# A change to a kernel

A Trainium2 kernel in raw Bass. Each change is traced through the code before it is run; then its result is given, and at the end why.

## The inputs

The reference program's inputs, by name, type and shape:

~~~text
L0_attn_x: float32 [8, 512, 128]
L0_attn_Wq_amp: float32 [128, 128]
L0_attn_Wk_amp: float32 [128, 128]
L0_attn_Wq_phi: float32 [128, 128]
L0_attn_Wk_phi: float32 [128, 128]
L0_attn_Wv: float32 [128, 128]
L0_attn_Wo: float32 [128, 128]
L0_attn_score_log_scale: float32 [16]
L0_ffn_Wqkv: float32 [384, 128]
L0_ffn_bqkv: float32 [384]
L0_ffn_Wo: float32 [128, 128]
L0_ffn_bo: float32 [128]
L0_ffn_g1: float32 [128]
L0_ffn_be1: float32 [128]
L0_ffn_g2: float32 [128]
L0_ffn_be2: float32 [128]
L0_ffn_Wg: float32 [8, 128]
L0_ffn_W1: float32 [8, 128, 512]
L0_ffn_b1: float32 [8, 512]
L0_ffn_W2: float32 [8, 512, 128]
L0_ffn_b2: float32 [8, 128]
L1_attn_Wq: float32 [128, 128]
L1_attn_bq: float32 [128]
L1_attn_Wk: float32 [128, 128]
L1_attn_bk: float32 [128]
L1_attn_Wv: float32 [128, 128]
L1_attn_bv: float32 [128]
L1_attn_Wo: float32 [128, 128]
L1_attn_bo: float32 [128]
L1_ffn_gate_w: float32 [8, 128]
L1_ffn_w1: float32 [8, 128, 352]
L1_ffn_w2: float32 [8, 352, 128]
L1_ffn_w3: float32 [8, 128, 352]
~~~

## The kernel

This version passes the check below. Parts that the changes do not touch are left out, as marked.

~~~python
from contextlib import ExitStack
import numpy as np
import concourse.bass as bass
from concourse import mybir
F32 = mybir.dt.float32
BF16 = mybir.dt.bfloat16
F16 = mybir.dt.float16
I32 = mybir.dt.int32
U32 = mybir.dt.uint32
ALU = mybir.AluOpType
ACT = mybir.ActivationFunctionType
X_AXIS = mybir.AxisListType.X
P = 128
B, S, D = 8, 512, 128
T = B * S
NT = T // P
NH = 16
HD = D // NH
MH = 4
MD = D // MH
E = 8
DF = 512
HID = 352
QT = S // P
GH = 4
# ... lines 26 to 28 left out
POS = P // B
# ... lines 30 to 36 left out
STACK_T = (F16, BF16)
KR = 48
SCALE0 = 256.0
SHIFT = (2.0 ** -14, 1.0)
(W_QA, W_KA, W_QP, W_KP, W_V0, W_O0, W_MQ, W_MK, W_MV, W_MO, W_Q1, W_K1, W_V1, W_O1) = range(14)
C_MQ, C_MK, C_Q1, C_K1, C_LS, C_PIH, C_EPS = range(7)
R_MV, R_MO, R_G1, R_BE1, R_G2, R_BE2, R_V1, R_O1 = range(8)
# ... lines 44 to 46 left out
    def __init__(self, sem, per=1, by=1):
        self.sem, self.per, self.by = sem, per, by
    def after(self, unit, k=0):
        return (n_of(unit) * self.per + k + 1) * self.by
    def done(self, unit):
        return (n_of(unit) + 1) * self.per * self.by
# ... lines 53 to 55 left out
    def __init__(self, turn, phase, cycle=2):
        self.turn, self.phase, self.cycle = turn, phase, cycle
# ... lines 58 to 79 left out
    def past(self, k):
        return not isinstance(self.turn, int) or self.n >= k
def in_steps(eng, units, depth, step, cycle=2, first=4):
    turns = (units - first) // cycle
    for t in range(first):
        step(Unit(t // cycle, t % cycle, cycle))
    with eng.Fori(0, turns) as i:
        for phase in range(cycle):
            step(Unit(i + first // cycle, phase, cycle))
    for t in range(first + cycle * turns, units + depth - 1):
        step(Unit(t // cycle, t % cycle, cycle))
def active(t, k, units):
    return not isinstance(t.turn, int) or 0 <= t.n - k < units
def wide(row):
    return row.unsqueeze(1).broadcast_to([P, QT, D])
def phase_resources(nc, ctx, phase):
    def sb(name, shape, dtype=F32):
        return ctx.enter_context(nc.sbuf_tensor(f"{phase}_{name}", shape, dtype))
# ... lines 98 to 111 left out
    def signal(name, per=1, by=1):
        sem = ctx.enter_context(nc.semaphore(f"{phase}_{name}"))
        numbers.append(sem.num)
        return Signal(sem, per, by)
    return sb, banks, signal
def setup(nc, k):
    with ExitStack() as ctx:
        sb, banks, signal = phase_resources(nc, ctx, "setup")
# ... lines 120 to 137 left out
        def _(sp):
# ... lines 139 to 142 left out
            rows = [k.arg["L0_ffn_bqkv"][2 * D:3 * D], k.arg["L0_ffn_bo"], k.arg["L0_ffn_g1"], k.arg["L0_ffn_be1"], k.arg["L0_ffn_g2"],
# ... lines 144 to 166 left out
        def _(pool):
# ... lines 168 to 183 left out
            pool.tensor_copy(k.identb[:, :], k.ident[:, :]).then_inc(ident_ready.sem, 1)
# ... lines 185 to 195 left out
            for n, m in enumerate(range(-(B - 1), B)):
                pool.wait_ge(base_set.sem, 16 + n)
                pool.affine_select(out=k.batch_mask[:, :], in_=k.batch_mask[:, :], compare_op=ALU.not_equal,
                                   fill=0.0, base=-POS * m, pattern=[[-1, P]], channel_multiplier=1)\
# ... lines 200 to 206 left out
        def _(pe):
            pe.wait_ge(ident_ready.sem, 1)
            for n in range(14):
                pe.wait_ge(raw_in[n].sem, 16)
                pe.transpose(turned_ps[:, n // 4, n % 4 * D:(n % 4 + 1) * D], wraw[:, n, :], k.ident[:, :])\
# ... lines 212 to 214 left out
            pe.transpose(turned_ps[:, 3, 256:256 + E], graw[:, 0, :], k.ident[0:E, 0:E])
            pe.transpose(turned_ps[:, 3, 256 + E:256 + 2 * E], graw[:, 1, :], k.ident[0:E, 0:E])\
              .then_inc(turned.sem, 1)
        @block.vector
        def _(dve):
            dve.memset(k.col[:, C_LS:C_LS + 1], float(np.log(SCALE0))).then_inc(scale_ready.sem, 1)
            dve.wait_ge(scale_exp.sem, 1)
            dve.tensor_scalar(k.hscale[:, :], k.hscale[:, :], float(HD) ** -0.5 * SCALE0 ** -2, None, ALU.mult)\
               .then_inc(scale_ready.sem, 1)
            dve.wait_ge(scale_ready.sem, 2)
def ln_stats(dve, src, stats, mv, stats_done, mv_done, unit, src_ready=None):
    if src_ready:
        dve.wait_ge(src_ready.sem, src_ready.done(unit))
    for j in range(QT):
        dve.bn_stats(stats[:, j, 0:6], src[:, j, :]).then_inc(stats_done.sem, 1)
    dve.wait_ge(stats_done.sem, stats_done.done(unit))
    dve.tensor_copy(stats[:, 0, 6:7], stats[:, 0, 0:1])
    for j in range(QT):
        dve.bn_aggr(mv[:, j, :], stats[:, j, 0:6]).then_inc(mv_done.sem, 1)
def ln_rstd(pool, k, mv, var_eps, rstd, mv_done, eps_done, rstd_done, unit):
    pool.wait_ge(mv_done.sem, mv_done.done(unit))
    pool.tensor_tensor(var_eps[:, :], mv[:, :, 1], k.ln_eps[:, :], ALU.add).then_inc(eps_done.sem, 1)
    pool.wait_ge(eps_done.sem, eps_done.done(unit))
    pool.tensor_tensor(rstd[:, :], var_eps[:, :], k.half[:, :], ALU.pow).then_inc(rstd_done.sem, 1)
def ln_apply(dve, dst, src, mv, rstd, rstd_done, xn_done, unit):
    dve.wait_ge(rstd_done.sem, rstd_done.done(unit))
    for j in range(QT):
        dve.tensor_scalar(dst[:, j, :], src[:, j, :], mv[:, j, 0:1], rstd[:, j:j + 1], ALU.subtract, ALU.mult)\
           .then_inc(xn_done.sem, 1)
def mix0(nc, k):
    UNITS = T // (QT * P)
    with ExitStack() as ctx:
# ... lines 247 to 263 stand in the diff
        y = sb("y", [P, 2, QT, D])
        yT = sb("yT", [P, QT * P])
        stats_a, stats_c = sb("stats_a", [P, QT, 7]), sb("stats_c", [P, QT, 7])
# ... lines 267 to 334 stand in the diff
                    .then_inc(res_g_done.sem, 1)
# ... lines 336 to 408 stand in the diff
                    pe.wait_ge(pT_ready.sem, pT_ready.done(u + 2))
# ... lines 410 to 569 stand in the diff
        c, t = divmod(n, NT)
        src = k.y[:, t, :] if layer == 0 else k.scaled[:, c, t, :]
        done = k.scattered[layer][n % 4]
        if n >= 4:
            pool.wait_ge(done.sem, n // 4 * 16)
        pool.indirect_dma_start(dst, bass.IndirectOffsetOnAxis(ap=k.rank_row[:, n:n + 1], axis=0), src, None)\
            .then_inc(done.sem, 16)
def norm1(nc, k):
    with ExitStack() as ctx:
        sb, banks, signal = phase_resources(nc, ctx, "norm1")
        z_tile = sb("z_tile", [P, 4, QT, D])
        xn = sb("xn", [P, 2, QT, D])
        xnT = sb("xnT", [P, 2, QT * P])
        stats, mv = sb("stats", [P, QT, 7]), sb("mv", [P, 2, QT, 2])
        var_eps, rstd = sb("var_eps", [P, 2, QT]), sb("rstd", [P, 2, QT])
        ps = banks("ps", 4)
        z_in = [signal(f"z_in{i}", by=16) for i in range(4)]
        summed, sum_kept = signal("summed"), signal("sum_kept")
        stats_done, mv_done, eps_done, rstd_done = signal("stats_done", QT), signal("mv_done", QT), signal("eps_done"), signal("rstd_done")
        xn_done, xn_kept, turned, turned_ready = signal("xn_done", QT), signal("xn_kept"), signal("turned"), signal("turned_ready")
        logits_ps, logits_done = signal("logits_ps"), signal("logits_done")
        block = ctx.enter_context(nc.Block())
        def here(u):
            return bass.ds(u.n * QT, QT)
        @block.sync
        def _(sp):
            def step(t):
                if t.past(4):
                    sp.wait_ge(xn_done.sem, xn_done.done(t - 4))
                    sp.wait_ge(sum_kept.sem, sum_kept.done(t - 4))
                sp.dma_start(z_tile[:, t.phase, :, :], k.z[bass.ds(t.n, 1), :, :].rearrange("b (j p) d -> p (b j) d", p=P))\
                  .then_inc(z_in[t.phase].sem, 16)
            in_steps(sp, B, 1, step, 4)
        @block.vector
        def _(dve):
            def step(t):
                if active(t, 0, B):
                    x_tile = z_tile[:, t.phase, :, :]
                    dve.wait_ge(z_in[t.phase].sem, (t.turn + 1) * 16)
                    dve.tensor_tensor(x_tile, x_tile, k.x_sum[:, here(t), :], ALU.add).then_inc(summed.sem, 1)
                    ln_stats(dve, x_tile, stats, mv[:, t.par, :, :], stats_done, mv_done, t, summed)
                if active(t, 1, B):
# ... lines 612 to 615 left out
                    ln_apply(dve, xn[:, u.par, :, :], z_tile[:, u.phase, :, :], mv[:, u.par, :, :], rstd[:, u.par, :],
                             rstd_done, xn_done, u)
                if active(t, 2, B):
                    u = t - 2
                    dve.wait_ge(logits_ps.sem, logits_ps.done(u))
                    dve.tensor_copy(k.logits[:, here(u), :], ps[:, 2 + u.par, 0:QT * E].rearrange("p (j e) -> p j e", j=QT))\
                       .then_inc(logits_done.sem, 1)
# ... lines 623 to 625 left out
            def step(t):
                ln_rstd(pool, k, mv[:, t.par, :, :], var_eps[:, t.par, :], rstd[:, t.par, :], mv_done, eps_done, rstd_done, t)
            in_steps(pool, B, 1, step, 4)
        @block.scalar
        def _(act):
            def step(t):
                act.wait_ge(summed.sem, summed.done(t))
                act.copy(k.x_sum[:, here(t), :], z_tile[:, t.phase, :, :]).then_inc(sum_kept.sem, 1)
                act.wait_ge(xn_done.sem, xn_done.done(t))
                act.copy(k.y[:, here(t), :], xn[:, t.par, :, :]).then_inc(xn_kept.sem, 1)
                act.wait_ge(turned.sem, turned.done(t))
                if t.past(2):
                    act.wait_ge(logits_ps.sem, logits_ps.done(t - 2))
                act.copy(xnT[:, t.par, :], ps[:, t.par, :]).then_inc(turned_ready.sem, 1)
# ... lines 640 to 660 left out
def prepare(nc, k, layer):
    COMP = 2 - layer
# ... lines 663 to 665 left out
    SPLIT = 3 if layer == 0 else 1
    DEPTH = SPLIT + 1
    FIRST = 6 if layer == 0 else 4
    with ExitStack() as ctx:
        sb, banks, signal = phase_resources(nc, ctx, f"prepare{layer}")
        x_tile = sb("x_tile", [P, 2, QT, D]) if layer == 0 else None
        xn = sb("xn", [P, 2, QT, D])
        xnT = sb("xnT", [P, QT * P])
        stats, mv = sb("stats", [P, QT, 7]), sb("mv", [P, QT, 2])
        var_eps, rstd = sb("var_eps", [P, QT]), sb("rstd", [P, QT])
# ... lines 676 to 678 left out
        if layer == 0:
            turn = sb("turn", [P, 2, S])
# ... lines 681 to 685 left out
        ps = banks("prep_ps", 7)
        XV, AMP, PHI, MS = 0, 1, 3, 5
        x_in = [signal(f"x_in{i}", by=16) for i in range(2)]
        stats_done, mv_done, eps_done, rstd_done = signal("stats_done", QT), signal("mv_done", QT), signal("eps_done"), signal("rstd_done")
        xn_done = signal("xn_done", QT if layer == 0 else 1)
        x_turned, xT_ready = signal("x_turned"), signal("xT_ready")
        projected, v_proj, v_ready = signal("projected"), signal("v_proj"), signal("v_ready")
# ... lines 693 to 715 left out
            def step(t):
                if layer == 0 and active(t, 0, B):
                    load(t)
                if active(t, DEPTH, B):
                    store(t - DEPTH)
# ... lines 721 to 874 left out
            def normalise(u):
                dve.wait_ge(inv_done.sem, inv_done.done(u))
                if u.past(1):
                    dve.wait_ge(vals_done.sem, vals_done.done(u - 1))
                dve.tensor_tensor(amp_n[:, :, :], amp[:, u.par, :, :], inv[:, :, :], ALU.mult).then_inc(amp_n_done.sem, 1)
# ... lines 880 to 944 left out
def route(nc, k, layer):
    COPIES = layer + 1
    W = COPIES * NT
# ... lines 948 to 950 left out
        sb, banks, signal = phase_resources(nc, ctx, f"route{layer}")
# ... lines 952 to 959 left out
        keep = sb("keep", [P, E, W])
# ... lines 961 to 971 left out
        probs = sb("probs", [P, NT, E])
        denom = sb("denom", [P, NT])
        share = sb("share", [P, COPIES, NT])
        ps = banks("route_ps", 2)
# ... lines 976 to 1063 left out
def experts(nc, k, layer):
# ... lines 1065 to 1067 left out
    src, dst = ((k.sorted0, k.done0), (k.sorted1, k.done1))[layer]
    LOADS = 5
    RING = 4
    with ExitStack() as ctx:
        sb, banks, signal = phase_resources(nc, ctx, f"experts{layer}")
        rows = sb("rows", [P, RING, 2, D])
# ... lines 1074 to 1081 left out
        ps = banks("experts_ps", 8)
        TURN, OUT = 0, 7
# ... lines 1084 to 1089 left out
        DEPTH = 3
# ... lines 1091 to 1123 left out
            def step(t):
                if active(t, 0, TL):
                    load(t)
                if active(t, 5, TL):
                    store(t - 5)
# ... lines 1129 to 1223 left out
            def step(t):
                if active(t, 1, TL):
                    into_hidden(t - 1)
                if active(t, 0, TL):
                    turn(t)
                if active(t, 2, TL):
                    out_of_hidden(t - 2)
# ... lines 1231 to 1235 left out
def attend(nc, k, layer):
    UNITS = B * NG
    RING = 4
    HP = GH // 2
    KM = KR + 2
    MCH, SCH = 5, 5
    stacks = ((k.q_stack, k.k_stack), (k.q_stack1, k.k_stack1))[layer]
    w_o = (W_O0, W_O1)[layer]
    half_t, shift = STACK_T[layer], SHIFT[layer]
    ident_half = (k.identh, k.identb)[layer]
    with ExitStack() as ctx:
        sb, banks, signal = phase_resources(nc, ctx, f"attend{layer}")
# ... lines 1248 to 1250 left out
        neg_max = sb("neg_max", [P, 2, 2, HP, QT])
        max_parts = sb("max_parts", [P, 2, 2, 2, HP * QT], half_t)
        maxT = sb("maxT", [2 * GH * QT, 2, P], half_t)
        probs = sb("probs", [P, 2, 2 * SCH, S])
# ... lines 1255 to 1259 left out
        x_tile = sb("x_tile", [P, 2, QT, D]) if layer == 0 else None
        ps = banks("attend_ps", 8)
        MAXB, PROB, MIX, TURN = 0, 4, 6, 7
# ... lines 1263 to 1266 left out
        scored, maxed = signal("scored", 2 * MCH), signal("maxed", MCH)
# ... lines 1268 to 1270 left out
        prob_ps, exped, masked = signal("prob_ps", 2 * SCH), signal("exped", 2 * SCH), signal("masked", QT)
        mixed, mixT_ready, mix_turned, inv_done, context_done = (signal(x) for x in ("mixed", "mixT_ready", "mix_turned", "inv_done", "context_done"))
        context_turned, contextT_ready, projected, added = (signal(x) for x in ("context_turned", "contextT_ready", "projected", "added"))
        x_in = [signal(f"x_in{i}", by=16) for i in range(2)]
# ... lines 1275 to 1284 left out
        DEPTH = 6
# ... lines 1286 to 1638 left out
    k.arg, k.out = dict(zip(names, args)), out
# ... lines 1640 to 1642 left out
        def sb(name, shape, dtype=F32):
            return ctx.enter_context(nc.sbuf_tensor(name, shape, dtype))
        k.x_flat = k.arg["L0_attn_x"]
# ... lines 1646 to 1650 left out
        k.wT = sb("wT", [P, 14, D])
        k.gateT = sb("gateT", [P, 2, E])
        k.row = sb("row", [P, 8, D])
        k.col = sb("col", [P, 7])
        k.hscale = sb("hscale", [P, NH])
        k.ident, k.identb = sb("ident", [P, P]), sb("identb", [P, P], BF16)
        k.identh, k.stairs = sb("identh", [P, P], F16), sb("stairs", [P, 2 * P], BF16)
        k.batch_mask = sb("batch_mask", [P, P], BF16)
        k.before, k.ones, k.head_mean = sb("before", [P, P]), sb("ones", [P, P]), sb("head_mean", [P, P])
        k.half, k.ln_eps = sb("half", [P, QT]), sb("ln_eps", [P, QT])
        k.counted_i, k.counted = sb("counted_i", [P, 64], I32), sb("counted", [P, 64])
        k.logits = sb("logits", [P, NT, E])
# ... lines 1663 to 1669 left out
        for phase in phases or PHASES:
# ... lines 1671 to 1696 left out
~~~

## The check

Each version is built for the chip and then run in the instruction-level simulator with its race detector on. The run must end, and the outputs must be finite and agree with the reference within bounds. A version can fail by a data race, a semaphore race, a deadlock, NaN or inf, wrong values, a read of memory that it has not written, or a refusal by the build. The simulator fills memory that was never written with NaN and refuses most reads of bytes that still belong to an earlier tile.

## Change 1, to the kernel above

~~~diff
--- before.py
+++ after.py
@@ -247,17 +247,22 @@
         sb, banks, signal = phase_resources(nc, ctx, "mix0")
         zeros = sb("zeros", [P, ROWS * D // P])
         x_tile = sb("x_tile", [P, 2, QT, D])
-        xn = sb("xn", [P, 2, QT, D])
+        xn = sb("xn", [P, 4, QT, D])
         xnT = sb("xnT", [P, QT * P])
         qT = sb("qT", [P, 2, QT * P])
-        k_heads = sb("k_heads", [P, 2, QT, MH, P])
-        v = sb("v", [P, 2, QT, D])
-        probs = sb("probs", [P, 2, MH, P])
+        kT = sb("kT", [P, 2, QT * P])
+        v = sb("v", [P, 4, QT, D])
+        score = sb("score", [P, 2, QT, MH, B])
+        top = sb("top", [P, QT * MH])
+        sums = sb("sums", [P, QT * MH])
+        same = sb("same", [P, P])
+        probs = sb("probs", [P, QT, MH, P])
         probsT = sb("probsT", [P, 2, MH, P])
-        neg_max = sb("neg_max", [P, 2, MH])
-        sums = sb("sums", [P, 2, MH])
-        rsums = sb("rsums", [P, 2, MH])
         mixedT = sb("mixedT", [P, QT * P])
+        v_bias, v_bias_wide = sb("v_bias", [P, 1]), sb("v_bias_wide", [P, P])
+        bias_row, bias_left = sb("bias_row", [P, D]), sb("bias_left", [P, D])
+        bias_split = sb("bias_split", [P, 3, D], BF16)
+        bias_parts, ones_b = sb("bias_parts", [96, D], BF16), sb("ones_b", [96, P], BF16)
         res = sb("res", [P, 2, QT, D])
         res_n = sb("res_n", [P, QT, D])
         res_g = sb("res_g", [P, QT, D])
@@ -267,68 +272,71 @@
         mv_a, mv_c = sb("mv_a", [P, QT, 2]), sb("mv_c", [P, QT, 2])
         ve_a, ve_c = sb("ve_a", [P, QT]), sb("ve_c", [P, QT])
         rstd_a, rstd_c = sb("rstd_a", [P, QT]), sb("rstd_c", [P, QT])
+        shift_a, shift_c = sb("shift_a", [P, QT]), sb("shift_c", [P, QT])
         ps = banks("mix_ps", 8)
-        XV, Q, K_, SC, PT, MX, OUT = 0, 1, 2, 3, 5, 6, 7
+        XQ, KV, SC, PT, MO = 0, 1, 2, 6, 7
         x_in = [signal(f"x_in{i}", B, 16) for i in range(2)]
-        heads_zero = signal("heads_zero")
+        v_bias_in = signal("v_bias_in", by=16)
+        same_set, bias_set = signal("same_set"), signal("bias_set")
+        bias_wide, bias_ps, bias_step, bias_rows = signal("bias_wide"), signal("bias_ps"), signal("bias_step"), signal("bias_rows", 3)
         zero_set, zero_out = signal("zero_set"), signal("zero_out", by=16)
         stats_a_done, mv_a_done = signal("stats_a_done", QT), signal("mv_a_done", QT)
-        eps_a_done, rstd_a_done = signal("eps_a_done"), signal("rstd_a_done")
+        eps_a_done, rstd_a_done, shift_a_done = signal("eps_a_done"), signal("rstd_a_done"), signal("shift_a_done")
         xn_done = signal("xn_done", QT)
         x_turned, xT_ready = signal("x_turned"), signal("xT_ready")
         q_proj, k_proj, v_proj = signal("q_proj"), signal("k_proj"), signal("v_proj")
-        q_ready, v_ready = signal("q_ready"), signal("v_ready")
-        k_ready_act, k_ready_dve = signal("k_ready_act", 2), signal("k_ready_dve", 2)
-        scored, maxed = signal("scored", QT), signal("maxed", QT)
-        exped, sums_inv, normed = signal("exped", QT * MH), signal("sums_inv", QT), signal("normed", QT)
-        p_turned, pT_ready, mixed = signal("p_turned", QT), signal("pT_ready", QT), signal("mixed", QT)
-        mixT_ready, projected, res_done, res_bias = (signal(x) for x in ("mixT_ready", "projected", "res_done", "res_bias"))
+        q_ready, k_ready, v_ready = signal("q_ready"), signal("k_ready"), signal("v_ready")
+        scored, score_kept = signal("scored"), signal("score_kept", MH)
+        topped, lowered, exped, summed, sums_inv, normed = (signal(x) for x in ("topped", "lowered", "exped", "summed", "sums_inv", "normed"))
+        spread, p_turned, pT_ready, mixed = signal("spread", QT), signal("p_turned", QT), signal("pT_ready", QT), signal("mixed", QT)
+        mixT_ready, projected, res_done = (signal(x) for x in ("mixT_ready", "projected", "res_done"))
         stats_c_done, mv_c_done = signal("stats_c_done", QT), signal("mv_c_done", QT)
-        eps_c_done, rstd_c_done = signal("eps_c_done"), signal("rstd_c_done")
+        eps_c_done, rstd_c_done, shift_c_done = signal("eps_c_done"), signal("rstd_c_done"), signal("shift_c_done")
         res_n_done, res_g_done, y_ready = signal("res_n_done", QT), signal("res_g_done"), signal("y_ready")
         y_kept = [signal(f"y_kept{i}", 1, 16) for i in range(2)]
         y_turned, yT_ready, logits_ps, logits_done = (signal(x) for x in ("y_turned", "yT_ready", "logits_ps", "logits_done"))
-        DEPTH = 4
+        DEPTH = 6
+        steps = [Unit(t // 4, t % 4, 4) for t in range(UNITS + DEPTH - 1)]
         block = ctx.enter_context(nc.Block())
+        def columns(j):
+            return slice(j * P, (j + 1) * P)
         @block.sync
         def _(sp):
             def load(u):
                 if u.past(2):
                     sp.wait_ge(xn_done.sem, xn_done.done(u - 2))
                 for b in range(B):
-                    src = k.x_flat[b, bass.ds(u.n * (QT * POS), QT * POS), :]
+                    src = k.x_flat[b, u.n * (QT * POS):(u.n + 1) * (QT * POS), :]
                     sp.dma_start(x_tile[b * POS:(b + 1) * POS, u.par, :, :],
                                  src.rearrange("(j s) d -> s j d", j=QT)).then_inc(x_in[u.par].sem, 16)
             def keep(u):
                 sp.wait_ge(y_ready.sem, y_ready.done(u))
-                sp.dma_start(k.y[:, bass.ds(u.n * QT, QT), :], y[:, u.par, :, :]).then_inc(y_kept[u.par].sem, 16)
+                sp.dma_start(k.y[:, u.n * QT:(u.n + 1) * QT, :], y[:, u.par, :, :]).then_inc(y_kept[u.par].sem, 16)
             fills = [(dst, a, min(8, TILES[layer] - a)) for layer, dst in enumerate((k.sorted0, k.sorted1))
                      for a in range(0, TILES[layer], 8)]
             def fill(dst, a, m):
                 sp.dma_start(dst[a * ROWS:(a + m) * ROWS, :].rearrange("(a p r) d -> p a (r d)", a=m, p=P),
                              zeros[:, :].unsqueeze(1).broadcast_to([P, m, ROWS * D // P])).then_inc(zero_out.sem, 16)
-            def step(t):
+            for t in steps:
                 if active(t, 0, UNITS):
                     load(t)
-                if isinstance(t.turn, int) and 1 <= t.n < 4:
+                if t.n == 0:
+                    sp.dma_start(v_bias[:, :], k.arg["L0_ffn_bqkv"][2 * D:3 * D].rearrange("(d o) -> d o", o=1))\
+                      .then_inc(v_bias_in.sem, 16)
+                if 1 <= t.n < 4:
                     sp.wait_ge(zero_set.sem, 1)
                     for f in fills[t.n - 1::3]:
                         fill(*f)
-                if active(t, 3, UNITS):
-                    keep(t - 3)
-            in_steps(sp, UNITS, DEPTH, step)
+                if active(t, 5, UNITS):
+                    keep(t - 5)
             for i in range(2):
                 sp.wait_ge(y_kept[i].sem, 16 * UNITS // 2)
             sp.wait_ge(zero_out.sem, 16 * len(fills))
         @block.gpsimd
         def _(pool):
             pool.memset(zeros[:, :], 0.0).then_inc(zero_set.sem, 1)
-            for half in range(2):
-                pool.memset(k_heads[:, half, :, :, :], 0.0).then_inc(heads_zero.sem, 1)
-            def add_bias(u):
-                pool.wait_ge(res_done.sem, res_done.done(u))
-                pool.tensor_tensor(res[:, u.par, :, :], res[:, u.par, :, :], wide(k.row[:, R_MO, :]), ALU.add)\
-                    .then_inc(res_bias.sem, 1)
+            pool.memset(bias_parts[:, :], 0.0).then_inc(bias_set.sem, 1)
+            pool.memset(ones_b[:, :], 1.0).then_inc(bias_set.sem, 1)
             def gain_and_bias(u):
                 pool.wait_ge(res_n_done.sem, res_n_done.done(u))
                 pool.tensor_tensor(res_g[:, :, :], res_n[:, :, :], wide(k.row[:, R_G1, :]), ALU.mult)\
@@ -336,73 +344,159 @@
                 pool.wait_ge(res_g_done.sem, res_g_done.done(u))
                 if u.past(2):
                     pool.wait_ge(y_turned.sem, y_turned.done(u - 2))
-                    pool.wait_ge(y_kept[u.par].sem, (u - 2).pair * 16 + 16)
+                    pool.wait_ge(y_kept[u.par].sem, (u - 2).n // 2 * 16 + 16)
                 pool.tensor_tensor(y[:, u.par, :, :], res_g[:, :, :], wide(k.row[:, R_BE1, :]), ALU.add)\
                     .then_inc(y_ready.sem, 1)
-            def step(t):
+            def spread_out(u, j):
+                if j == 0:
+                    pool.wait_ge(same_set.sem, 1)
+                    pool.wait_ge(normed.sem, normed.done(u))
+                if u.past(1):
+                    pool.wait_ge(p_turned.sem, p_turned.after(u - 1, j))
+                pool.tensor_tensor(probs[:, j, :, :].rearrange("p h (b s) -> p h b s", b=B),
+                                   score[:, u.par, j, :, :].unsqueeze(3).broadcast_to([P, MH, B, POS]),
+                                   same[:, :].rearrange("p (b s) -> p b s", b=B).unsqueeze(1).broadcast_to([P, MH, B, POS]),
+                                   ALU.mult).then_inc(spread.sem, 1)
+            for t in steps:
+                if active(t, 5, UNITS):
+                    gain_and_bias(t - 5)
+                if active(t, 2, UNITS):
+                    spread_out(t - 2, 0)
+                    spread_out(t - 2, 1)
+                if active(t, 4, UNITS):
+                    if (t - 4).past(1):
+                        pool.wait_ge(res_n_done.sem, res_n_done.done(t - 5))
+                    ln_rstd(pool, k, mv_c, ve_c, rstd_c, mv_c_done, eps_c_done, rstd_c_done, t - 4)
+                if active(t, 2, UNITS):
+                    spread_out(t - 2, 2)
+                    spread_out(t - 2, 3)
                 if active(t, 0, UNITS):
+                    if t.past(1):
+                        pool.wait_ge(xn_done.sem, xn_done.done(t - 1))
                     ln_rstd(pool, k, mv_a, ve_a, rstd_a, mv_a_done, eps_a_done, rstd_a_done, t)
-                if active(t, 2, UNITS):
-                    add_bias(t - 2)
-                    ln_rstd(pool, k, mv_c, ve_c, rstd_c, mv_c_done, eps_c_done, rstd_c_done, t - 2)
-                    gain_and_bias(t - 2)
-            in_steps(pool, UNITS, DEPTH, step)
         @block.scalar
         def _(act):
-            def exponentials(u, j):
-                act.wait_ge(maxed.sem, maxed.after(u, j))
-                if u.past(1) or j >= 2:
-                    act.wait_ge(p_turned.sem, p_turned.after(u, j - 2))
-                for h in range(MH):
-                    act.activation(probs[:, j % 2, h, :], ps[:, SC + j % 2, h * P:(h + 1) * P], ACT.Exp,
-                                   bias=neg_max[:, j % 2, h:h + 1], accum_out=sums[:, j % 2, h:h + 1])\
-                       .then_inc(exped.sem, 1)
             def copy_probs(u, j):
                 act.wait_ge(p_turned.sem, p_turned.after(u, j))
                 if u.past(1) or j >= 2:
                     act.wait_ge(mixed.sem, mixed.after(u, j - 2))
                 act.copy(probsT[:, j % 2, :, :], ps[:, PT, :]).then_inc(pT_ready.sem, 1)
-            def copy_xT(u):
-                act.wait_ge(x_turned.sem, x_turned.done(u))
-                if u.past(1):
-                    act.wait_ge(v_proj.sem, v_proj.done(u - 1))
-                act.copy(xnT[:, :], ps[:, XV, :]).then_inc(xT_ready.sem, 1)
-            def keys(u):
-                act.wait_ge(k_proj.sem, k_proj.done(u))
-                act.wait_ge(heads_zero.sem, 2)
-                for h in range(2):
-                    rows = slice(MD * h, MD * (h + 1))
-                    act.activation(k_heads[rows, u.par, :, h, :],
-                                   ps[rows, K_, :].rearrange("p (j t) -> p j t", j=QT), ACT.Identity,
-                                   bias=k.col[rows, C_MK:C_MK + 1]).then_inc(k_ready_act.sem, 1)
-            def copy_mixed(u):
-                act.wait_ge(mixed.sem, mixed.done(u))
-                if u.past(1):
-                    act.wait_ge(projected.sem, projected.done(u - 1))
-                act.copy(mixedT[:, :], ps[:, MX, :]).then_inc(mixT_ready.sem, 1)
-            def copy_yT(u):
-                act.wait_ge(y_turned.sem, y_turned.done(u))
-                if u.past(1):
-                    act.wait_ge(logits_ps.sem, logits_ps.done(u - 1))
-                act.copy(yT[:, :], ps[:, PT, :]).then_inc(yT_ready.sem, 1)
-            def step(t):
-                for j in range(QT + 1):
-                    if active(t, 1, UNITS):
-                        if j < QT:
-                            exponentials(t - 1, j)
-                        if j >= 1:
-                            copy_probs(t - 1, j - 1)
-                    if j == 1 and active(t, 0, UNITS):
-                        copy_xT(t)
-                    if j == 3 and active(t, 0, UNITS):
-                        keys(t)
+            for t in steps:
                 if active(t, 1, UNITS):
-                    copy_mixed(t - 1)
+                    u = t - 1
+                    act.wait_ge(shift_a_done.sem, shift_a_done.done(u))
+                    if u.past(4):
+                        act.wait_ge(res_done.sem, res_done.done(u - 4))
+                    for j in range(QT):
+                        act.activation(xn[:, u.phase, j, :], x_tile[:, u.par, j, :], ACT.Identity, bias=shift_a[:, j:j + 1],
+                                       scale=rstd_a[:, j:j + 1]).then_inc(xn_done.sem, 1)
                 if active(t, 3, UNITS):
-                    copy_yT(t - 3)
-            in_steps(act, UNITS, DEPTH, step)
+                    copy_probs(t - 3, 0)
+                if active(t, 1, UNITS):
+                    u = t - 1
+                    act.wait_ge(x_turned.sem, x_turned.done(u))
+                    if u.past(1):
+                        act.wait_ge(v_proj.sem, v_proj.done(u - 1))
+                    act.copy(xnT[:, :], ps[:, XQ, :]).then_inc(xT_ready.sem, 1)
+                if active(t, 2, UNITS):
+                    u = t - 2
+                    act.wait_ge(lowered.sem, lowered.done(u))
+                    eight = score[:, u.par, :, :, :].rearrange("p j h b -> p (j h b)")
+                    act.activation(eight, eight, ACT.Exp).then_inc(exped.sem, 1)
+                if active(t, 3, UNITS):
+                    copy_probs(t - 3, 1)
+                if active(t, 1, UNITS):
+                    u = t - 1
+                    act.wait_ge(k_proj.sem, k_proj.done(u))
+                    if u.past(2):
+                        act.wait_ge(scored.sem, scored.done(u - 2))
+                    act.activation(kT[:, u.par, :], ps[:, KV, :], ACT.Identity, bias=k.col[:, C_MK:C_MK + 1]).then_inc(k_ready.sem, 1)
+                if active(t, 3, UNITS):
+                    u = t - 3
+                    copy_probs(u, 2)
+                    copy_probs(u, 3)
+                    act.wait_ge(mixed.sem, mixed.done(u))
+                    if u.past(1):
+                        act.wait_ge(projected.sem, projected.done(u - 1))
+                    act.copy(mixedT[:, :], ps[:, MO, :]).then_inc(mixT_ready.sem, 1)
+                if active(t, 5, UNITS):
+                    u = t - 5
+                    act.wait_ge(y_turned.sem, y_turned.done(u))
+                    if u.past(1):
+                        act.wait_ge(logits_ps.sem, logits_ps.done(u - 1))
+                    act.copy(yT[:, :], ps[:, PT, :]).then_inc(yT_ready.sem, 1)
+                if active(t, 4, UNITS):
+                    u = t - 4
+                    act.wait_ge(shift_c_done.sem, shift_c_done.done(u))
+                    if u.past(1):
+                        act.wait_ge(res_g_done.sem, res_g_done.done(u - 1))
+                    for j in range(QT):
+                        act.activation(res_n[:, j, :], res[:, u.par, j, :], ACT.Identity, bias=shift_c[:, j:j + 1],
+                                       scale=rstd_c[:, j:j + 1]).then_inc(res_n_done.sem, 1)
         @block.tensor
         def _(pe):
+            def mask(u):
+                if u.past(1):
+                    pe.wait_ge(score_kept.sem, score_kept.done(u - 1))
+                for h in range(MH):
+                    pe.matmul(ps[:, SC + h, :], k.identb[:, :], k.batch_mask[:, :].unsqueeze(1).broadcast_to([P, QT, P]),
+                              start=True, stop=False)
+            def scores(u):
+                pe.wait_ge(q_ready.sem, q_ready.done(u))
+                pe.wait_ge(k_ready.sem, k_ready.done(u))
+                for j in range(QT):
+                    for h in range(MH):
+                        rows = slice(MD * h, MD * (h + 1))
+                        mm = pe.matmul(ps[:, SC + h, columns(j)], qT[rows, u.par, columns(j)], kT[rows, u.par, columns(j)],
+                                       start=False, stop=(j == QT - 1))
+                mm.then_inc(scored.sem, 1)
+            def turn_x(u):
+                pe.wait_ge(xn_done.sem, xn_done.done(u))
+                if u.past(1):
+                    pe.wait_ge(q_ready.sem, q_ready.done(u - 1))
+                for j in range(QT):
+                    mm = pe.transpose(ps[:, XQ, columns(j)], xn[:, u.phase, j, :], k.ident[:, :])
+                mm.then_inc(x_turned.sem, 1)
+            def project_k(u):
+                pe.wait_ge(xT_ready.sem, xT_ready.done(u))
+                if u.past(1):
+                    pe.wait_ge(v_ready.sem, v_ready.done(u - 1))
+                pe.matmul(ps[:, KV, :], k.wT[:, W_MK, :], xnT[:, :], start=True, stop=True).then_inc(k_proj.sem, 1)
+            def project_q(u):
+                pe.matmul(ps[:, XQ, :], k.wT[:, W_MQ, :], xnT[:, :], start=True, stop=True).then_inc(q_proj.sem, 1)
+            def project_v(u):
+                pe.wait_ge(k_ready.sem, k_ready.done(u))
+                for j in range(QT):
+                    mm = pe.matmul(ps[:, KV, columns(j)], xnT[:, columns(j)], k.wT[:, W_MV, :], start=True, stop=True)
+                mm.then_inc(v_proj.sem, 1)
+            def turn_probs(u, j):
+                pe.wait_ge(spread.sem, spread.after(u, j))
+                if j >= 1:
+                    pe.wait_ge(pT_ready.sem, pT_ready.after(u, j - 1))
+                elif u.past(3):
+                    pe.wait_ge(logits_done.sem, logits_done.done(u - 3))
+                elif u.past(1):
+                    pe.wait_ge(pT_ready.sem, pT_ready.done(u - 1))
+                for h in range(MH):
+                    mm = pe.transpose(ps[:, PT, columns(h)], probs[:, j, h, :], k.ident[:, :])
+                mm.then_inc(p_turned.sem, 1)
+            def mix(u, j):
+                pe.wait_ge(pT_ready.sem, pT_ready.after(u, j))
+                if j == 0:
+                    pe.wait_ge(v_ready.sem, v_ready.done(u))
+                    if u.past(1):
+                        pe.wait_ge(res_done.sem, res_done.done(u - 1))
+                for h in range(MH):
+                    mm = pe.matmul(ps[MD * h:MD * (h + 1), MO, columns(j)], v[:, u.phase, j, MD * h:MD * (h + 1)],
+                                   probsT[:, j % 2, h, :], start=True, stop=True)
+                mm.then_inc(mixed.sem, 1)
+            def project_out(u):
+                pe.wait_ge(mixT_ready.sem, mixT_ready.done(u))
+                pe.wait_ge(bias_rows.sem, bias_rows.done(0))
+                pe.matmul(ps[:, MO, :], ones_b[:, :], bias_parts[:, :].unsqueeze(1).broadcast_to([96, QT, D]), start=True, stop=False)
+                for j in range(QT):
+                    mm = pe.matmul(ps[:, MO, columns(j)], mixedT[:, columns(j)], k.wT[:, W_MO, :], start=False, stop=(j == QT - 1))
+                mm.then_inc(projected.sem, 1)
             def turn_y(u):
                 pe.wait_ge(y_ready.sem, y_ready.done(u))
                 if active(u, -2, UNITS):
@@ -410,160 +504,134 @@
                 if u.past(1):
                     pe.wait_ge(logits_done.sem, logits_done.done(u - 1))
                 for j in range(QT):
-                    mm = pe.transpose(ps[:, PT, j * P:(j + 1) * P], y[:, u.par, j, :], k.ident[:, :])
+                    mm = pe.transpose(ps[:, PT, columns(j)], y[:, u.par, j, :], k.ident[:, :])
                 mm.then_inc(y_turned.sem, 1)
             def logits(u):
                 pe.wait_ge(yT_ready.sem, yT_ready.done(u))
                 for j in range(QT):
-                    mm = pe.matmul(ps[:, PT, j * E:(j + 1) * E], yT[:, j * P:(j + 1) * P], k.gateT[:, 0, :],
-                                   start=True, stop=True)
+                    mm = pe.matmul(ps[:, PT, j * E:(j + 1) * E], yT[:, columns(j)], k.gateT[:, 0, :], start=True, stop=True)
                 mm.then_inc(logits_ps.sem, 1)
-            def project_out(u):
-                pe.wait_ge(mixT_ready.sem, mixT_ready.done(u))
-                if u.past(1):
-                    pe.wait_ge(res_done.sem, res_done.done(u - 1))
-                for j in range(QT):
-                    mm = pe.matmul(ps[:, OUT, j * P:(j + 1) * P], mixedT[:, j * P:(j + 1) * P], k.wT[:, W_MO, :],
-                                   start=True, stop=True)
-                mm.then_inc(projected.sem, 1)
-            def turn_x(u):
-                pe.wait_ge(xn_done.sem, xn_done.done(u))
-                if u.past(1):
-                    pe.wait_ge(v_ready.sem, v_ready.done(u - 1))
-                for j in range(QT):
-                    mm = pe.transpose(ps[:, XV, j * P:(j + 1) * P], xn[:, u.par, j, :], k.ident[:, :])
-                mm.then_inc(x_turned.sem, 1)
-            def project_qk(u):
-                pe.wait_ge(xT_ready.sem, xT_ready.done(u))
-                if u.past(1):
-                    pe.wait_ge(q_ready.sem, q_ready.done(u - 1))
-                    pe.wait_ge(k_ready_act.sem, k_ready_act.done(u - 1))
-                    pe.wait_ge(k_ready_dve.sem, k_ready_dve.done(u - 1))
-                pe.matmul(ps[:, K_, :], k.wT[:, W_MK, :], xnT[:, :], start=True, stop=True).then_inc(k_proj.sem, 1)
-                pe.matmul(ps[:, Q, :], k.wT[:, W_MQ, :], xnT[:, :], start=True, stop=True).then_inc(q_proj.sem, 1)
-            def project_v(u):
-                for j in range(QT):
-                    mm = pe.matmul(ps[:, XV, j * P:(j + 1) * P], xnT[:, j * P:(j + 1) * P], k.wT[:, W_MV, :],
-                                   start=True, stop=True)
-                mm.then_inc(v_proj.sem, 1)
-            def scores(u, j):
-                if j == 0:
-                    pe.wait_ge(q_ready.sem, q_ready.done(u))
-                    pe.wait_ge(k_ready_act.sem, k_ready_act.done(u))
-                    pe.wait_ge(k_ready_dve.sem, k_ready_dve.done(u))
-                if u.past(1) or j >= 2:
-                    pe.wait_ge(exped.sem, exped.after(u, MH * (j - 1) - 1))
-                pe.matmul(ps[:, SC + j % 2, :], qT[:, u.par, j * P:(j + 1) * P], k_heads[:, u.par, j, :, :],
-                          start=True, stop=False)
-                pe.matmul(ps[:, SC + j % 2, :], k.identb[:, :],
-                          k.batch_mask[:, :].unsqueeze(1).broadcast_to([P, MH, P]), start=False, stop=True)\
-                  .then_inc(scored.sem, 1)
-            def turn_probs(u, j):
-                pe.wait_ge(normed.sem, normed.after(u, j))
-                if j >= 1:
-                    pe.wait_ge(pT_ready.sem, pT_ready.after(u, j - 1))
-                elif u.past(3):
-                    pe.wait_ge(logits_done.sem, logits_done.done(u - 3))
-                elif u.past(1):
-                    pe.wait_ge(pT_ready.sem, pT_ready.done(u - 1))
-                for h in range(MH):
-                    mm = pe.transpose(ps[:, PT, h * P:(h + 1) * P], probs[:, j % 2, h, :], k.ident[:, :])
-                mm.then_inc(p_turned.sem, 1)
-            def mix(u, j):
-                pe.wait_ge(pT_ready.sem, pT_ready.after(u, j))
-                if j == 0:
-                    pe.wait_ge(v_ready.sem, v_ready.done(u))
-                    if u.past(1):
-                        pe.wait_ge(mixT_ready.sem, mixT_ready.done(u - 1))
-                for h in range(MH):
-                    mm = pe.matmul(ps[MD * h:MD * (h + 1), MX, j * P:(j + 1) * P],
-                                   v[:, u.par, j, MD * h:MD * (h + 1)], probsT[:, j % 2, h, :],
-                                   start=True, stop=True)
-                mm.then_inc(mixed.sem, 1)
-            def step(t):
-                for j in range(QT + 2):
-                    if active(t, 1, UNITS):
-                        for i in (0, 1) if j == 0 else (j + 1,):
-                            if i < QT:
-                                scores(t - 1, i)
-                        if 1 <= j <= QT:
-                            turn_probs(t - 1, j - 1)
-                        if j >= 2:
-                            mix(t - 1, j - 2)
-                    if j == 0 and active(t, 2, UNITS):
-                        project_out(t - 2)
-                    if j == 1 and active(t, 0, UNITS):
-                        turn_x(t)
-                    if j == 2 and active(t, 0, UNITS):
-                        project_qk(t)
-                    if j == 3 and active(t, 0, UNITS):
-                        project_v(t)
-                if active(t, 3, UNITS):
-                    turn_y(t - 3)
-                    logits(t - 3)
-            in_steps(pe, UNITS, DEPTH, step)
+            pe.wait_ge(bias_wide.sem, 1)
+            pe.matmul(ps[:, MO, 0:D], v_bias_wide[:, :], k.wT[:, W_MO, :], start=True, stop=True).then_inc(bias_ps.sem, 1)
+            for t in steps:
+                projects, softmaxes, mixes = (active(t, n, UNITS) for n in (1, 2, 3))
+                if softmaxes:
+                    mask(t - 2)
+                    scores(t - 2)
+                if mixes:
+                    turn_probs(t - 3, 0)
+                if projects:
+                    turn_x(t - 1)
+                if mixes:
+                    turn_probs(t - 3, 1)
+                    mix(t - 3, 0)
+                if projects:
+                    project_k(t - 1)
+                    project_q(t - 1)
+                if mixes:
+                    turn_probs(t - 3, 2)
+                    mix(t - 3, 1)
+                if projects:
+                    project_v(t - 1)
+                if mixes:
+                    turn_probs(t - 3, 3)
+                    mix(t - 3, 2)
+                    mix(t - 3, 3)
+                if active(t, 5, UNITS):
+                    turn_y(t - 5)
+                if mixes:
+                    project_out(t - 3)
+                if active(t, 5, UNITS):
+                    logits(t - 5)
         @block.vector
         def _(dve):
-            def evacuate(u):
-                dve.wait_ge(k_proj.sem, k_proj.done(u))
-                for h in range(2, MH):
-                    rows = slice(MD * h, MD * (h + 1))
-                    dve.wait_ge(heads_zero.sem, 2)
-                    dve.tensor_scalar(k_heads[rows, u.par, :, h, :], ps[rows, K_, :].rearrange("p (j t) -> p j t", j=QT),
-                                      k.col[rows, C_MK:C_MK + 1], None, ALU.add).then_inc(k_ready_dve.sem, 1)
-                dve.wait_ge(q_proj.sem, q_proj.done(u))
-                dve.tensor_scalar(qT[:, u.par, :], ps[:, Q, :], k.col[:, C_MQ:C_MQ + 1], float(MD) ** -0.5,
-                                  ALU.add, ALU.mult).then_inc(q_ready.sem, 1)
-                dve.wait_ge(v_proj.sem, v_proj.done(u))
-                if u.past(2):
-                    dve.wait_ge(mixed.sem, mixed.done(u - 2))
-                dve.tensor_tensor(v[:, u.par, :, :], ps[:, XV, :].rearrange("p (j d) -> p j d", j=QT),
-                                  wide(k.row[:, R_MV, :]), ALU.add).then_inc(v_ready.sem, 1)
-            def maxima(u, j):
-                dve.wait_ge(scored.sem, scored.after(u, j))
-                dve.tensor_reduce(neg_max[:, j % 2, :], ps[:, SC + j % 2, :].rearrange("p (h t) -> p h t", h=MH),
-                                  X_AXIS, ALU.max, negate=True).then_inc(maxed.sem, 1)
-            def normalise(u, j):
-                dve.wait_ge(exped.sem, exped.after(u, MH * (j + 1) - 1))
-                dve.reciprocal(rsums[:, j % 2, :], sums[:, j % 2, :]).then_inc(sums_inv.sem, 1)
-                dve.wait_ge(sums_inv.sem, sums_inv.after(u, j))
-                p = probs[:, j % 2, :, :]
-                dve.tensor_tensor(p, p, rsums[:, j % 2, :].unsqueeze(2).broadcast_to([P, MH, P]), ALU.mult)\
-                   .then_inc(normed.sem, 1)
-            def step(t):
+            dve.tensor_scalar(same[:, :], k.batch_mask[:, :], 0.0, None, ALU.is_equal).then_inc(same_set.sem, 1)
+            dve.wait_ge(v_bias_in.sem, 16)
+            dve.tensor_scalar(v_bias_wide[:, :], k.ones[:, :], v_bias[:, :], None, ALU.mult).then_inc(bias_wide.sem, 1)
+            def split_bias():
+                dve.wait_ge(bias_ps.sem, 1)
+                dve.tensor_tensor(bias_row[:, :], ps[:, MO, 0:D], k.row[:, R_MO, :], ALU.add).then_inc(bias_step.sem, 1)
+                dve.wait_ge(bias_step.sem, 1)
+                dve.tensor_copy(bias_split[:, 0, :], bias_row[:, :]).then_inc(bias_step.sem, 1)
+                dve.wait_ge(bias_step.sem, 2)
+                dve.tensor_tensor(bias_left[:, :], bias_row[:, :], bias_split[:, 0, :], ALU.subtract).then_inc(bias_step.sem, 1)
+                dve.wait_ge(bias_step.sem, 3)
+                dve.tensor_copy(bias_split[:, 1, :], bias_left[:, :]).then_inc(bias_step.sem, 1)
+                dve.wait_ge(bias_step.sem, 4)
+                dve.tensor_tensor(bias_split[:, 2, :], bias_left[:, :], bias_split[:, 1, :], ALU.subtract).then_inc(bias_step.sem, 1)
+                dve.wait_ge(bias_step.sem, 5)
+                dve.wait_ge(bias_set.sem, 2)
+                for n in range(3):
+                    dve.tensor_copy(bias_parts[32 * n:32 * n + 1, :], bias_split[32 * n:32 * n + 1, n, :]).then_inc(bias_rows.sem, 1)
+            def keep_scores(u, h):
+                if h == 0:
+                    dve.wait_ge(scored.sem, scored.done(u))
+                    if u.past(2):
+                        dve.wait_ge(spread.sem, spread.done(u - 2))
+                dve.tensor_reduce(score[:, u.par, :, h, :], ps[:, SC + h, :].rearrange("p (j b s) -> p j b s", j=QT, b=B),
+                                  X_AXIS, ALU.max).then_inc(score_kept.sem, 1)
+            def lower(u):
+                rows = score[:, u.par, :, :, :].rearrange("p j h b -> p (j h) b")
+                dve.wait_ge(score_kept.sem, score_kept.done(u))
+                dve.tensor_reduce(top[:, :], rows, X_AXIS, ALU.max).then_inc(topped.sem, 1)
+                dve.wait_ge(topped.sem, topped.done(u))
+                dve.tensor_tensor(rows, rows, top[:, :].unsqueeze(2).broadcast_to([P, QT * MH, B]), ALU.subtract)\
+                   .then_inc(lowered.sem, 1)
+            def normalise(u):
+                rows = score[:, u.par, :, :, :].rearrange("p j h b -> p (j h) b")
+                dve.wait_ge(exped.sem, exped.done(u))
+                dve.tensor_reduce(sums[:, :], rows, X_AXIS, ALU.add).then_inc(summed.sem, 1)
+                dve.wait_ge(summed.sem, summed.done(u))
+                dve.reciprocal(sums[:, :], sums[:, :]).then_inc(sums_inv.sem, 1)
+                dve.wait_ge(sums_inv.sem, sums_inv.done(u))
+                dve.tensor_tensor(rows, rows, sums[:, :].unsqueeze(2).broadcast_to([P, QT * MH, B]), ALU.mult).then_inc(normed.sem, 1)
+            def shift(out, mv, rstd, rstd_done, shift_done, u):
+                dve.wait_ge(rstd_done.sem, rstd_done.done(u))
+                dve.scalar_tensor_tensor(out=out[:, :], in0=mv[:, :, 0], scalar=-1.0, in1=rstd[:, :], op0=ALU.mult, op1=ALU.mult)\
+                   .then_inc(shift_done.sem, 1)
+            for t in steps:
+                if t.n == 1:
+                    split_bias()
+                if active(t, 1, UNITS):
+                    shift(shift_a, mv_a, rstd_a, rstd_a_done, shift_a_done, t - 1)
+                if active(t, 4, UNITS):
+                    u = t - 4
+                    dve.wait_ge(projected.sem, projected.done(u))
+                    if u.past(2):
+                        dve.wait_ge(res_n_done.sem, res_n_done.done(u - 2))
+                    dve.tensor_tensor(res[:, u.par, :, :], ps[:, MO, :].rearrange("p (j d) -> p j d", j=QT), xn[:, u.phase, :, :],
+                                      ALU.add).then_inc(res_done.sem, 1)
+                if active(t, 2, UNITS):
+                    for h in range(MH):
+                        keep_scores(t - 2, h)
+                    lower(t - 2)
+                if active(t, 2, UNITS):
+                    normalise(t - 2)
+                if active(t, 1, UNITS):
+                    u = t - 1
+                    dve.wait_ge(q_proj.sem, q_proj.done(u))
+                    if u.past(2):
+                        dve.wait_ge(scored.sem, scored.done(u - 2))
+                    dve.tensor_scalar(qT[:, u.par, :], ps[:, XQ, :], k.col[:, C_MQ:C_MQ + 1], float(MD) ** -0.5,
+                                      ALU.add, ALU.mult).then_inc(q_ready.sem, 1)
+                if active(t, 4, UNITS):
+                    ln_stats(dve, res[:, t.par, :, :], stats_c, mv_c, stats_c_done, mv_c_done, t - 4, res_done)
+                if active(t, 1, UNITS):
+                    u = t - 1
+                    dve.wait_ge(v_proj.sem, v_proj.done(u))
+                    if u.past(4):
+                        dve.wait_ge(mixed.sem, mixed.done(u - 4))
+                    dve.tensor_copy(v[:, u.phase, :, :], ps[:, KV, :].rearrange("p (j d) -> p j d", j=QT)).then_inc(v_ready.sem, 1)
                 if active(t, 0, UNITS):
-                    dve.wait_ge(x_in[t.par].sem, (t.pair + 1) * (16 * B))
+                    dve.wait_ge(x_in[t.par].sem, (t.n // 2 + 1) * (16 * B))
                     ln_stats(dve, x_tile[:, t.par, :, :], stats_a, mv_a, stats_a_done, mv_a_done, t)
-                for j in range(QT + 1):
-                    if active(t, 1, UNITS):
-                        if j >= 1:
-                            normalise(t - 1, j - 1)
-                        for i in (0, 1) if j == 0 else (j + 1,):
-                            if i < QT:
-                                maxima(t - 1, i)
-                    if j == 0 and active(t, 2, UNITS):
-                        u = t - 2
-                        dve.wait_ge(projected.sem, projected.done(u))
-                        dve.tensor_tensor(res[:, u.par, :, :], ps[:, OUT, :].rearrange("p (j d) -> p j d", j=QT),
-                                          xn[:, u.par, :, :], ALU.add).then_inc(res_done.sem, 1)
-                    if j == 1 and active(t, 0, UNITS):
-                        ln_apply(dve, xn[:, t.par, :, :], x_tile[:, t.par, :, :], mv_a, rstd_a, rstd_a_done, xn_done, t)
-                    if j == 3 and active(t, 2, UNITS):
-                        dve.wait_ge(res_bias.sem, res_bias.done(t - 2))
-                        ln_stats(dve, res[:, t.par, :, :], stats_c, mv_c, stats_c_done, mv_c_done, t - 2)
-                    if j == 4 and active(t, 2, UNITS):
-                        u = t - 2
-                        if u.past(1):
-                            dve.wait_ge(res_g_done.sem, res_g_done.done(u - 1))
-                        ln_apply(dve, res_n, res[:, u.par, :, :], mv_c, rstd_c, rstd_c_done, res_n_done, u)
-                if active(t, 0, UNITS):
-                    evacuate(t)
-                if active(t, 3, UNITS):
-                    dve.wait_ge(logits_ps.sem, logits_ps.done(t - 3))
-                    dve.tensor_copy(k.logits[:, bass.ds((t - 3).n * QT, QT), :],
-                                    ps[:, PT, 0:QT * E].rearrange("p (j e) -> p j e", j=QT))\
-                       .then_inc(logits_done.sem, 1)
-            in_steps(dve, UNITS, DEPTH, step)
+                if active(t, 4, UNITS):
+                    shift(shift_c, mv_c, rstd_c, rstd_c_done, shift_c_done, t - 4)
+                if active(t, 5, UNITS):
+                    u = t - 5
+                    dve.wait_ge(logits_ps.sem, logits_ps.done(u))
+                    dve.tensor_copy(k.logits[:, u.n * QT:(u.n + 1) * QT, :],
+                                    ps[:, PT, 0:QT * E].rearrange("p (j e) -> p j e", j=QT)).then_inc(logits_done.sem, 1)
 def scatter(pool, k, layer, copies):
     dst = (k.sorted0, k.sorted1)[layer]
     for n in copies:
~~~

### Trace

1. Hunks in order.
 - Buffers: `xn` and `v` grow to 4 slots. `k_heads` becomes `kT`. `score`, `top`, `same` and the bias tiles are new. `probs` gets one slot per j.
 - Banks are XQ 0, KV 1, SC 2 to 5, PT 6, MO 7. There are new signals, DEPTH is 6, and `steps` is unrolled over t = 0..12 because UNITS = 4096/512 = 8.
 - sync: `v_bias` load, `keep(t - 5)`.
 - pool: `add_bias` gone, `spread_out` new.
 - ACT: normalises x and res, and does one Exp.
 - PE: mask first, then 32-row scores; bias through a matmul.
 - DVE: block maxima, softmax over 8, bias split, `shift`.

2. Space. `k_heads` took 16 KiB per partition and is gone. `xn` and `v` add 4 KiB each, `probs` adds 4 KiB, `kT` takes 4 KiB, and `score` takes 1 KiB. Growth is small. Eight banks are named and `banks("mix_ps", 8)` supplies eight.

3. Is the new softmax the same function? The mask receives 0 where p - i = 16m for m = -7..7, so each (query, batch) block of 16 keys has one unmasked key. `keep_scores` reduces `"p (j b s) -> p j b s"` by max, leaving that key's score. `same` is 1 exactly where the mask is 0, so `spread_out` puts each probability back in its column. The mask's base value is left out, but the earlier max and Exp also relied on it being very low. `lower` subtracts the maximum of the 8, Exp follows, and `normalise` divides by the sum. The values agree.

4. PSUM accumulation in SC+h. `mask(u)` writes 512 columns with start=True, and four matmuls per bank then use start=False on 128 columns each. The Trainium skill's PSUM page says a write without first_mm adds where the bit is set, and the mask matmul set every column. Could row tiles meet in one bank? After its full-height mask matmul, bank SC+h sees only row tile 32h. The single `scored` increment sits on the last matmul; the TensorE page says matmuls complete in program order, row tiles included. `mask(u)` waits `score_kept.done(u - 1)` = 4u, all four reads.

5. XQ and KV. `turn_x(u)` waits `q_ready.done(u - 1)`. `project_q(u)` follows the `xT_ready.done(u)` wait of `project_k`, so ACT has read the transpose. `project_k` waits `v_ready(u - 1)` and `project_v` waits `k_ready(u)`. `xnT` is rewritten after `v_proj(u - 1)`, the last of its three readers. `kT` and `qT` each wait `scored.done(u - 2)`.

6. PT. At t=6, `turn_probs(3, 0)` waits `logits_done.done(0)`; logits(0) was issued at t=5. Units 1 and 2 run at t=4, 5 before any logits, so `pT_ready.done(u - 1)` is right. `turn_y(t - 5)` waits `pT_ready.done(u + 2)`, which is unit t-3. At t=11 no mixing remains and `logits_done.done(5)` guards it. `logits` follows `yT_ready`.

7. MO. `mix(u, 0)` waits `res_done.done(u - 1)`, and `project_out` waits `mixT_ready.done(u)`. Unit 0 has no `res_done` wait, though the bias product was in MO: can `mix(0, 0)` overwrite it early? It waits `v_ready.done(0)`, which DVE increments at t=1 after `split_bias`, whose own `bias_step` waits require the PSUM read to have finished. That order is closed.

8. Bias arithmetic. Each probability row sums to 1, so the v bias contributes `v_bias @ W_MO`; `v_bias_wide` yields that on every partition. `bias_row` adds R_MO. Three bf16 parts hold about fp32 precision and land on rows 0, 32, 64 after `bias_set` 2. All other rows of `bias_parts` are zeroed, so the K=96 product with ones is the bias. The wait is `bias_rows.done(0)` = 3; `n_of` is left out, so its handling of an integer is unseen. The copies start in one quadrant on both sides, and `v_bias` is read only after 16.

9. xn and res. ACT computes x·rstd + shift, with shift = -mean·rstd. Slot `u.phase` is rewritten after `res_done.done(u - 4)`, which follows `projected` and hence the transpose. `load(u)` waits `xn_done.done(u - 2)`, which lies behind the statistics too. `res` waits `res_n_done(u - 2)`. For `v`, `mixed.done(u - 4)` covers reuse.

10. Single-slot statistics. Pool rewrites `rstd_a` after `xn_done(t - 1)` and `rstd_c` after `res_n_done(t - 5)`. Does anything stop `shift_c` being overwritten while ACT reads it? `shift` first waits `rstd_c_done(u)`, which pool reaches only past `res_n_done(u - 1)`. The same chain closes `shift_a`. `mv_c` for unit 6 at t=10 is written after DVE's own `stats_c_done` wait, with the earlier `shift_c` ahead of it in the strict FIFO. `res_n` is guarded by `res_g_done(u - 1)`.

11. score and probs. `keep_scores(u)` waits `spread.done(u - 2)`, 4(u-1) increments, before reusing the parity slot. In-place steps each wait their own signal: `score_kept`, `topped`, `lowered`, `exped`, `summed`, `sums_inv`, `normed`. `spread_out(u, j)` waits `p_turned.after(u - 1, j)`. For probsT at u=1, j=0, `mixed.after(1, -2)` = 3, which is unit 0, j=2, the last reader of slot 0.

12. Deadlock, middle trip t=6.
 - ACT: xn(5) needs shift_a(5), DVE's first item, which needs pool's last item of t=5.
 - PE: scores(4) needs t=5 results; turn_probs(3,0) needs spread at t=5; turn_x(5) needs xn(5).
 - DVE: res(2) needs projected(2) from t=5, then the maxima and `lower`. ACT's Exp(4) sits after the xT copy, which PE can feed. `normalise` follows.
 - Pool: spread(4,0) and (4,1) need p_turned(3,0) and (3,1). PE's turn 1 needs only pT(3,0), copied before xT. rstd_c(2) needs DVE's stats_c, after q(5), which needs xT only. spread(4,2) and (4,3) need PE's turns 2 and 3 of unit 3, whose spreads are already done.
 - `mix(3, 0)` needs res_done(2), early in DVE's step. yT(1), then res_n(2), come last on ACT after rstd_c(2).
 No cycle appears.

13. First and last trips. At t=0 DVE waits `v_bias_in`, issued after load(0), which waits for nothing. PE's preamble waits `bias_wide`, earlier on DVE than `split_bias`. At t=12 only the unit-7 tail runs. `y_kept` ends at 64 per parity, matching `16 * UNITS // 2`. For y at u=2, the wait is 0//2·16+16 = 16, the single store of unit 0.

14. Operands. `spread_out` reads SBUF only, with three free dims of which two merge. Every PSUM reader is ACT or DVE. Each matmul writes at most one bank. Row bases 0/32/64/96 are listed tile positions. The mask's broadcast operand has the same form as the removed one.

15. Weighing. No fault was found. The riskiest access is the reuse of MO among bias product, mixing and projection, closed by the `mixT_ready.done(u)` wait of `project_out`, by `pe.wait_ge(res_done.sem, res_done.done(u - 1))` and, for unit 0, by the `v_ready` wait. What remains is `n_of(0)`, the 96-row matmul and rounding moving a downstream route. The forecast is a pass.

Verdict before the run: it passes the check (chance of passing: 82 in 100).

### Result

The version passed the check. It also gave the right result on a Trainium2 chip.

## Why change 1 passed

A near version failed with a data race:

~~~text
PsumBankConflict: PSUM bank conflict (core 0): DVE READ(mix0_mix_ps) and the earlier PE WRITE(mix0_mix_ps) both use PSUM bank 2, partitions 0-31, and nothing orders them: the earlier instruction is PE instruction #36 and engine DVE is only synchronized with PE instructions through #35.
Prior Instruction I-859 :  PE Matmult out=[dt.float32@mix0_mix_ps_set+1152:[[4096, 128], [1, 128]]] in=[dt.float32@mix0_kT_set+128:[[1024, 32], [1, 128]], dt.float32@mix0_qT_set+128:[[1024, 32], [1, 128]]] start_tensor_calc=False stop_tensor_calc=False tile_size=(32, 128) tile_position=(0, 0) 
[cut]
~~~

From that version to this one (the hunks that bear on the fault; 3 others are left out):

~~~diff
--- before.py
+++ after.py
@@ -287,5 +287,5 @@
         q_proj, k_proj, v_proj = signal("q_proj"), signal("k_proj"), signal("v_proj")
         q_ready, k_ready, v_ready = signal("q_ready"), signal("k_ready"), signal("v_ready")
-        scored, score_kept = signal("scored", QT), signal("score_kept", QT)
+        scored, score_kept = signal("scored"), signal("score_kept", MH)
         topped, lowered, exped, summed, sums_inv, normed = (signal(x) for x in ("topped", "lowered", "exped", "summed", "sums_inv", "normed"))
         spread, p_turned, pT_ready, mixed = signal("spread", QT), signal("p_turned", QT), signal("pT_ready", QT), signal("mixed", QT)
@@ -442,14 +442,13 @@
                     pe.matmul(ps[:, SC + h, :], k.identb[:, :], k.batch_mask[:, :].unsqueeze(1).broadcast_to([P, QT, P]),
                               start=True, stop=False)
-            def scores(u, j):
-                if j == 0:
-                    pe.wait_ge(q_ready.sem, q_ready.done(u))
-                    pe.wait_ge(k_ready.sem, k_ready.done(u))
-                for h in range(MH):
-                    rows = slice(MD * h, MD * (h + 1))
-                    mm = pe.matmul(ps[:, SC + h, columns(j)], qT[rows, u.par, columns(j)], kT[rows, u.par, columns(j)],
-                                   start=False, stop=(j == QT - 1))
-                    if h == MH - 1:
-                        mm.then_inc(scored.sem, 1)
+            def scores(u):
+                pe.wait_ge(q_ready.sem, q_ready.done(u))
+                pe.wait_ge(k_ready.sem, k_ready.done(u))
+                for j in range(QT):
+                    for h in range(MH):
+                        rows = slice(MD * h, MD * (h + 1))
+                        mm = pe.matmul(ps[:, SC + h, columns(j)], qT[rows, u.par, columns(j)], kT[rows, u.par, columns(j)],
+                                       start=False, stop=(j == QT - 1))
+                mm.then_inc(scored.sem, 1)
             def turn_x(u):
                 pe.wait_ge(xn_done.sem, xn_done.done(u))
@@ -519,13 +518,9 @@
                 if softmaxes:
                     mask(t - 2)
-                    scores(t - 2, 0)
-                    scores(t - 2, 1)
+                    scores(t - 2)
                 if mixes:
                     turn_probs(t - 3, 0)
                 if projects:
                     turn_x(t - 1)
-                if softmaxes:
-                    scores(t - 2, 2)
-                    scores(t - 2, 3)
                 if mixes:
                     turn_probs(t - 3, 1)
@@ -569,9 +564,10 @@
                 for n in range(3):
                     dve.tensor_copy(bias_parts[32 * n:32 * n + 1, :], bias_split[32 * n:32 * n + 1, n, :]).then_inc(bias_rows.sem, 1)
-            def keep_scores(u, j):
-                dve.wait_ge(scored.sem, scored.after(u, j))
-                if j == 0 and u.past(2):
-                    dve.wait_ge(spread.sem, spread.done(u - 2))
-                dve.tensor_reduce(score[:, u.par, j, :, :], ps[:, SC:SC + MH, columns(j)].rearrange("p h (b s) -> p h b s", b=B),
+            def keep_scores(u, h):
+                if h == 0:
+                    dve.wait_ge(scored.sem, scored.done(u))
+                    if u.past(2):
+                        dve.wait_ge(spread.sem, spread.done(u - 2))
+                dve.tensor_reduce(score[:, u.par, :, h, :], ps[:, SC + h, :].rearrange("p (j b s) -> p j b s", j=QT, b=B),
                                   X_AXIS, ALU.max).then_inc(score_kept.sem, 1)
             def lower(u):
~~~

The easiest place to break was banks SC to SC+3, where PE accumulates scores that DVE reduces. One bank holds all four query tiles of a head, so the first tile's results share a bank with matmuls still to come.

The near version incremented `scored` at `h == MH - 1` of every j, and `keep_scores(u, j)` waited `scored.after(u, j)`. The message shows the result. The Matmult output offset 1152 is 2·512 + 128: bank 2, columns 128 to 255, so h = 0, j = 1. It is PE #36, and DVE is synchronized only through #35, likely the j = 0, h = 3 matmul that carried the increment. The columns read and written are disjoint, but the bank is the same.

The deciding rule stands in the message and in the Trainium skill's PSUM page: order two engines by bank and 32-partition quadrant, not by address. The page says such a collision raises an error and can return wrong data; the near version on a chip is not run.

Here one `mm.then_inc(scored.sem, 1)` follows all 16 score matmuls, and DVE first runs `dve.wait_ge(scored.sem, scored.done(u))`. In the other direction, `mask(u)` waits `score_kept.done(u - 1)`, four reductions per unit. The kernel before the change alternated `SC + j % 2`, with one tile's scores for all heads in a bank.

The trace in hindsight. The forecast was right. Step 4 decided the score banks: the single `scored` increment on the last matmul and the 4u `score_kept` wait. It did not state the bank rule, and the closing step ranked MO reuse as riskiest.

Step 12 is false at "after q(5), which needs xT only". `project_q(5)` follows `turn_probs(3, 1)`, `mix(3, 0)` and `project_k(5)` on PE, so it also needs pT(3, 0), `res_done` of unit 2 and `v_ready` of unit 4. On DVE, q(5) also stands behind `normalise(4)`, hence Exp(4). None of these depends on rstd_c(2), so no cycle forms.

Steps 3 and 8 rested on the unprinted mask base and `n_of`. The pass settles both for this test, along with the 96-row matmul and the routing under new rounding.

To carry over. When scores of several tiles are regrouped into one PSUM bank, check that the reader on another engine is ordered with every matmul into that bank and quadrant (it waits for the last one, or the later ones wait for its read), not merely with those into the columns it reads.
